# A change to a kernel

A Trainium2 kernel in raw Bass. Each change is traced through the code before it is run; then its result is given, and at the end why.

## The inputs

From the reference program:

~~~python
kernel_name = 'mk_flamingo_gated_d1_seqx_r8_e96fe5'
~~~

The reference program's inputs, by name, type and shape:

~~~text
x: float32 [16, 64, 512]
ctx_1024: float32 [16, 64, 128]
g_xattn: float32 [1]
g_ffn: float32 [1]
L0_xattn_Wq: float32 [64, 64]
L0_xattn_Wk: float32 [64, 64]
L0_xattn_Wv: float32 [64, 64]
L0_xattn_Wskip: float32 [64, 64]
L0_ffn_c1_w: float32 [16, 512]
L0_ffn_c2_w: float32 [1792, 16]
L0_ffn_w1: float32 [1792, 512]
L0_ffn_w2t: float32 [1792, 512]
~~~

## The kernel

This version passes the check below. Parts that the changes do not touch are left out, as marked.

~~~python
import concourse.bass as bass
from concourse import mybir
from contextlib import ExitStack
def flamingo_gated_layer(
    nc: bass.Bass,
    x: bass.AP,
    ctx: bass.AP,
    g_xattn: bass.AP,
    g_ffn: bass.AP,
    Wq: bass.AP,
    Wk: bass.AP,
    Wv: bass.AP,
# ... lines 13 to 18 left out
):
# ... lines 20 to 25 left out
    P = 128
    B, C, N = x.shape
    M = ctx.shape[2]
    R = c1_w.shape[0]
    F = w1.shape[0]
    BLK = 32
    TILES = B * C // P
    PAIR = P // C
    ND = N // P
    NF = F // P
    GF = 4
    GROUPS = [(g, min(GF, NF - g)) for g in range(0, NF, GF)]
    NG = len(GROUPS)
    GW = GF * P
# ... lines 40 to 45 stand in the diff
    w1_rows = w1.rearrange("(k p) n -> p k n", p=P)
    w2_rows = w2t.rearrange("(k p) n -> p k n", p=P)
    c2_rows = c2_w.rearrange("(k p) r -> p k r", p=P)
    stack = ExitStack()
    with stack:
        def sb(name, shape, dt=f32):
            return stack.enter_context(nc.sbuf_tensor(name, shape, dt))
        def bank(name):
            return stack.enter_context(nc.psum_tensor(name, [P, 512], f32))
        def sem(name):
            return stack.enter_context(nc.semaphore(name))
        w1T_hi = sb("w1T_hi", [P, ND, F], f32r)
        w1T_lo = sb("w1T_lo", [P, ND, F], f32r)
        w2_hi = sb("w2_hi", [P, NF, N], f32r)
        w2_lo = sb("w2_lo", [P, NF, N], f32r)
        c2T = sb("c2T", [P, F], f32r)
        c1T_parts = sb("c1T_parts", [P, ND, 2, P // 2 // R, R], f32r)
        G_hi = sb("G_hi", [P, P], f32r)
        G_lo = sb("G_lo", [P, P], f32r)
        WT_hi = sb("WT_hi", [P, 2, P], f32r)
        WT_lo = sb("WT_lo", [P, 2, P], f32r)
        ident = sb("ident", [P, P])
# ... lines 68 to 74 left out
        W_in = sb("W_in", [C, 4, C])
        W_bd = sb("W_bd", [P, 4, P])
        c2_raw = sb("c2_raw", [P, NF, R])
        w2_stage = sb("w2_stage", [P, W2_SLOTS, N])
# ... lines 79 to 83 left out
        rstd1 = sb("rstd1", [P, 1])
        centred = sb("centred", [P, N])
        up = sb("up", [P, N])
        up_hi = sb("up_hi", [P, N], f32r)
        up_lo = sb("up_lo", [P, N], f32r)
        ctx_all = sb("ctx_all", [P, TILES, M])
        ctx_hi = sb("ctx_hi", [P, M], f32r)
        ctx_lo = sb("ctx_lo", [P, M], f32r)
        A_hi = sb("A_hi", [P, PAIR * M], f32r)
        A_lo = sb("A_lo", [P, PAIR * M], f32r)
        v_hi = sb("v_hi", [P, 2 * PAIR, C], f32r)
        v_lo = sb("v_lo", [P, 2 * PAIR, C], f32r)
        neg_max = sb("neg_max", [P, ND * PAIR])
        row_sum = sb("row_sum", [P, ND * PAIR])
        inv_sum = sb("inv_sum", [P, ND * PAIR])
        probs = sb("probs", [P, ND, PAIR, M])
        PT_hi = sb("PT_hi", [P, PAIR, N], f32r)
        PT_lo = sb("PT_lo", [P, PAIR, N], f32r)
        stats2 = sb("stats2", [P, 6])
        mv2 = sb("mv2", [P, 2])
        rstd2 = sb("rstd2", [P, 1])
        xf = sb("xf", [P, N])
        xfT_hi = sb("xfT_hi", [P, ND, P], f32r)
        xfT_lo = sb("xfT_lo", [P, ND, P], f32r)
# ... lines 108 to 110 left out
        first = sb("first", [P, 2, GW], bf16)
        h = sb("h", [P, 2, GW])
        hT_hi = sb("hT_hi", [P, 2, GW], f32r)
# ... lines 114 to 127 stand in the diff
        s_ctx = [sem("ctx0_in"), sem("ctxrest_in")]
        s_w1 = [sem(f"w1_slot{n}_in") for n in range(W1_SLOTS)]
        s_w2 = [sem(f"w2_slot{n}_in") for n in range(W2_SLOTS)]
# ... lines 131 to 135 left out
        wprod_ready = sem("wprod_ready")
        whi_ready = sem("whi_ready")
        wlo_ready = sem("wlo_ready")
        w1_turned = sem("w1_turned")
        w1_hi_ready = sem("w1_hi_ready")
        w1_lo_ready = sem("w1_lo_ready")
# ... lines 142 to 147 stand in the diff
        c2_top_ready = sem("c2_top_ready")
        c2_parts_ready = sem("c2_parts_ready")
        c2_turned = sem("c2_turned")
# ... lines 151 to 156 left out
        rstd1_ready = sem("rstd1_ready")
        up_ready = sem("up_ready")
        up_hi_ready = sem("up_hi_ready")
# ... lines 160 to 165 stand in the diff
        c1_zeroed = sem("c1_zeroed")
        energy_done = sem("energy_done")
        neg_max_ready = sem("neg_max_ready")
        exp_ready = sem("exp_ready")
        inv_sum_ready = sem("inv_sum_ready")
        probs_ready = sem("probs_ready")
        probs_turned = sem("probs_turned")
        PT_hi_ready = sem("PT_hi_ready")
        PT_lo_ready = sem("PT_lo_ready")
# ... lines 175 to 183 left out
        xfT_hi_ready = sem("xfT_hi_ready")
# ... lines 185 to 192 left out
        H_done = sem("H_done")
        h_ready = sem("h_ready")
        h_turned = sem("h_turned")
        hT_hi_ready = sem("hT_hi_ready")
# ... lines 197 to 199 left out
        def wait_past(eng, semaphore, n):
            if not isinstance(n, int) or n > 0:
                eng.wait_ge(semaphore, n)
# ... lines 203 to 208 stand in the diff
            return ap.rearrange("p a b -> p (a b)")
        def chunks(ps):
            return ps[:].rearrange("p (d f) -> p d f", d=ND)
        def at_tile(buf, t):
            return buf[:, bass.ds(t, 1), :].rearrange("p o w -> p (o w)")
        def three_passes(ps, lhs_hi, lhs_lo, rhs_hi, rhs_lo, start=True, stop=True):
# ... lines 215 to 226 stand in the diff
            sp.wait_ge(c1_zeroed, 1)
            sp.dma_start(c1_in[0:R, :], c1_w).then_inc(s_c1, 16)
            def load_w1(k0, k1):
                for k in range(k0, k1):
                    slot = k % W1_SLOTS
                    if k >= W1_SLOTS:
                        sp.wait_ge(w1_turned, k - W1_SLOTS + 1)
                    sp.dma_start(w1_stage[slot], w1_rows[:, k, :]).then_inc(s_w1[slot], 16)
            def load_w2(k0, k1):
                for k in range(k0, k1):
                    slot = k % W2_SLOTS
                    if k >= W2_SLOTS:
                        sp.wait_ge(w2_lo_ready, k - W2_SLOTS + 1)
                    sp.dma_start(w2_stage[:, slot, :], w2_rows[:, k, :]).then_inc(s_w2[slot], 16)
# ... lines 241 to 255 stand in the diff
            sp.wait_ge(s_out, 16 * TILES)
        @block.gpsimd
        def _(pool):
            nc.gpsimd.memset(ident[:], 0.0).then_inc(zeroed, 1)
            nc.gpsimd.memset(minus_half[:], -0.5).then_inc(consts_ready, 1)
            nc.gpsimd.memset(eps[:], EPS).then_inc(consts_ready, 1)
            nc.gpsimd.memset(over_n[:], 1.0 / N).then_inc(consts_ready, 1)
            nc.gpsimd.memset(minus_over_n[:], -1.0 / N).then_inc(consts_ready, 1)
            for buf in (A_hi[:], A_lo[:], v_hi[:], v_lo[:]):
# ... lines 265 to 286 left out
            def up_low(t):
                pool.wait_ge(up_hi_ready, t + 1)
                nc.gpsimd.tensor_tensor(up_lo[:], up[:], up_hi[:].bitcast(f32), ALU.subtract).then_inc(up_lo_ready, 1)
            def normalise(t):
                for half in range(2):
                    pool.wait_ge(inv_sum_ready, t * 2 + half + 1)
                    js = slice(half * ND // 2, (half + 1) * ND // 2)
                    cols = slice(half * ND * PAIR // 2, (half + 1) * ND * PAIR // 2)
                    pr = probs[:, js, :, :].rearrange("p j b m -> p (j b) m")
                    nc.gpsimd.tensor_tensor(pr, pr, inv_sum[:, cols].unsqueeze(2).to_broadcast([P, ND * PAIR // 2, M]),
# ... lines 297 to 323 stand in the diff
            body(0)
            with pool.Fori(1, TILES - 1) as t:
                body(t)
        @block.scalar
        def _(act):
            def centre(t):
                nc.scalar.activation(centred[:], at_tile(rows, t), ACT.Copy, accum_out=x_sum[:]).then_inc(x_sum_ready, 1)
                ctx_high(t)
                act.wait_ge(neg_mean_ready, t + 1)
                nc.scalar.activation(centred[:], centred[:], ACT.Identity, bias=neg_mean[:]).then_inc(centred_ready, 1)
                act.wait_ge(centred_ready, t + 1)
                nc.scalar.activation(up[:], centred[:], ACT.Square, accum_out=square_sum[:]).then_inc(square_sum_ready, 1)
            def norm1(t):
                act.wait_ge(rstd1_ready, t + 1)
                nc.scalar.activation(up[:], centred[:], ACT.Copy, scale=rstd1[:]).then_inc(up_ready, 1)
                act.wait_ge(up_ready, t + 1)
                nc.scalar.activation(up_hi[:], up[:], ACT.Copy).then_inc(up_hi_ready, 1)
            def ctx_high(t):
# ... lines 342 to 354 stand in the diff
                    for jj in range(ND // 2):
                        for b in range(PAIR):
                            j = half * ND // 2 + jj
                            col = j * PAIR + b
                            at = (jj * PAIR + b) * M
                            last = nc.scalar.activation(probs[:, j, b, :], att_ps[half][:, at:at + M], ACT.Exp,
                                                        bias=neg_max[:, col:col + 1],
                                                        accum_out=row_sum[:, col:col + 1])
                    last.then_inc(exp_ready, 1)
            def PT_high(t):
                for b in range(PAIR):
                    act.wait_ge(probs_turned, t * 2 + b + 1)
                    nc.scalar.activation(PT_hi[:, b, :], att_ps[b][:], ACT.Copy).then_inc(PT_hi_ready, 1)
            def xfT_high(t):
                act.wait_ge(xf_turned, t + 1)
                nc.scalar.activation(flat(xfT_hi), xf_bank(t)[:], ACT.Copy).then_inc(xfT_hi_ready, 1)
            def t_high(t):
                act.wait_ge(t_done, t + 1)
                nc.scalar.activation(t_parts[:], inter_ps[0][:, 0:P], ACT.Copy).then_inc(t_hi_ready, 1)
# ... lines 374 to 384 stand in the diff
                    act.wait_ge(s_w2[slot], 16 * (k // W2_SLOTS + 1))
                    nc.scalar.activation(w2_hi[:, k, :], w2_stage[:, slot, :], ACT.Copy).then_inc(w2_hi_ready, 1)
            act.wait_ge(consts_ready, 2)
            nc.scalar.activation(tanh_g[:, 0:1], eps[:], ACT.Tanh).then_inc(tanh_ready, 1)
            act.wait_ge(s_x[0], 16)
            centre(0)
            act.wait_ge(wprod_ready, 1)
# ... lines 392 to 437 stand in the diff
                    w2_high(8, 12)
                hT_high(t, 3)
                xfT_high(t + 1)
# ... lines 441 to 447 stand in the diff
                body(t)
            for g in range(NG):
                hT_high(TILES - 1, g)
        @block.vector
        def _(dve):
            nc.vector.memset(c1_in[:], 0.0).then_inc(c1_zeroed, 1)
# ... lines 454 to 466 stand in the diff
                nc.vector.tensor_reduce(neg_max[:, half * w:(half + 1) * w],
                                        att_ps[half][:].rearrange("p (k m) -> p k m", m=M), AX.X, ALU.max,
                                        negate=True).then_inc(neg_max_ready, 1)
            def inv_sums(t, half):
                w = ND * PAIR // 2
                dve.wait_ge(exp_ready, t * 2 + half + 1)
                nc.vector.reciprocal(inv_sum[:, half * w:(half + 1) * w], row_sum[:, half * w:(half + 1) * w]
                                     ).then_inc(inv_sum_ready, 1)
            def PT_low(t):
                for b in range(PAIR):
                    dve.wait_ge(PT_hi_ready, t * 2 + b + 1)
                    nc.vector.tensor_tensor(PT_lo[:, b, :], att_ps[b][:], PT_hi[:, b, :].bitcast(f32), ALU.subtract
                                            ).then_inc(PT_lo_ready, 1)
            def x2_step(t):
                dve.wait_ge(xattn_done, t + 1)
                nc.vector.scalar_tensor_tensor(at_tile(rows, t), att_ps[0][:], tanh_g[:, 0:1], at_tile(rows, t),
                                               ALU.mult, ALU.add).then_inc(x2_ready, 1)
                dve.wait_ge(consts2_ready, 2)
# ... lines 485 to 489 left out
            def xf_step(t):
                dve.wait_ge(rstd2_ready, t + 1)
                nc.vector.tensor_scalar(xf[:], at_tile(rows, t), mv2[:, 0:1], rstd2[:], ALU.subtract, ALU.mult).then_inc(xf_ready, 1)
            def xfT_low(t):
                dve.wait_ge(xfT_hi_ready, t + 1)
                nc.vector.tensor_tensor(flat(xfT_lo), xf_bank(t)[:], flat(xfT_hi).bitcast(f32), ALU.subtract).then_inc(xfT_lo_ready, 1)
            def t_low(t):
                dve.wait_ge(t_hi_ready, t + 1)
                for rs in (slice(P // 4, P // 2), slice(3 * P // 4, P)):
                    last = nc.vector.tensor_tensor(t_parts[rs, :], inter_ps[0][rs, 0:P], t_parts[rs, :].bitcast(f32), ALU.subtract)
                last.then_inc(t_ready, 1)
            def w1_low(k0, k1):
# ... lines 502 to 508 stand in the diff
                scan(t, g)
            def find_max(t, g):
                w = GROUPS[g][1] * P
                n = t * NG + g
                dve.wait_ge(inter_done, n + 1)
                blocks = inter_ps[g % 2][:, 0:w].rearrange("p (b i) -> p b i", i=BLK)
# ... lines 515 to 519 left out
            def scan(t, g):
# ... lines 521 to 523 left out
                nc.vector.tensor_tensor_scan(first[:, g % 2, 0:w], doubling[:, 0:w], is_max[:, 0:w], 0.0,
                                             ALU.mult, ALU.add).then_inc(first_ready, 1)
            def mask(t, g):
                w = GROUPS[g][1] * P
                n = t * NG + g
                dve.wait_ge(H_done, n + 1)
                dve.wait_ge(first_ready, n + 1)
                nc.vector.scalar_tensor_tensor(h[:, g % 2, 0:w], first[:, g % 2, 0:w], 1.0, H_ps[g % 2][:, 0:w],
                                               ALU.is_equal, ALU.mult).then_inc(h_ready, 1)
# ... lines 533 to 539 stand in the diff
                nc.vector.scalar_tensor_tensor(at_tile(rows, t), ffn_ps[:], tanh_g[:, 1:2], at_tile(rows, t),
# ... lines 541 to 582 stand in the diff
                    result(t - 1)
                mask(t, 0)
                find_max(t, 1)
                AV_low(t + 1)
# ... lines 587 to 610 left out
            t = TILES - 1
# ... lines 612 to 614 left out
            for g in range(NG):
                mask(t, g)
                hT_low(t, g)
                if g + 2 < NG:
                    choose(t, g + 2)
# ... lines 620 to 632 stand in the diff
                    cs = slice(j % 2 * PAIR * M, (j % 2 + 1) * PAIR * M)
                    last = three_passes(att_ps[j // 2][:, cs], up_hi[:, js], up_lo[:, js], A_hi[:], A_lo[:])
# ... lines 635 to 646 stand in the diff
                    pe.wait_ge(PT_lo_ready, t * 2 + b + 1)
                    vs = slice(PAIR * b, PAIR * (b + 1))
                    last = three_passes(att_ps[0][:], flat2(v_hi[:, vs, :]), flat2(v_lo[:, vs, :]), PT_hi[:, b, :], PT_lo[:, b, :],
                                        False, b == PAIR - 1)
                last.then_inc(xattn_done, 1)
            def turn_xf(t):
                pe.wait_ge(xf_ready, t + 1)
                for d in range(ND):
                    last = nc.tensor.transpose(xf_bank(t)[:, d * P:(d + 1) * P], xf[:, d * P:(d + 1) * P], ident[:])
                last.then_inc(xf_turned, 1)
            def low_rank(t):
                pe.wait_ge(xfT_lo_ready, t + 1)
                for d in range(ND):
                    c1 = c1T_parts[:, d, :, :, :].rearrange("p a b r -> p (a b r)")
                    nc.tensor.matmul(inter_ps[0][:, 0:P], c1, xfT_hi[:, d, :], start=d == 0, stop=False)
                    last = nc.tensor.matmul(inter_ps[0][:, 0:P], c1, xfT_lo[:, d, :], start=False, stop=d == ND - 1)
                last.then_inc(t_done, 1)
            def inter(t, g):
                k0, n = GROUPS[g]
                if g == 0:
                    pe.wait_ge(t_ready, t + 1)
                if g >= 2:
# ... lines 669 to 690 stand in the diff
                ks = range(n) if part is None else range(part * n // 2, (part + 1) * n // 2)
                if ks[0] == 0:
                    pe.wait_ge(hT_lo_ready, t * NG + g + 1)
                    pe.wait_ge(w2_lo_ready, k0 + n)
                for k in ks:
                    fs = slice(k * P, (k + 1) * P)
                    last = three_passes(ffn_ps[:], hT_hi[:, g % 2, fs], hT_lo[:, g % 2, fs], w2_hi[:, k0 + k, :], w2_lo[:, k0 + k, :],
                                        k0 + k == 0, k0 + k == NF - 1)
                if k0 + ks[-1] == NF - 1:
                    last.then_inc(ffn_done, 1)
            def turn_w1(k0, k1):
# ... lines 702 to 763 stand in the diff
                down(t, 0)
                H(t, 2)
                turn_probs(t + 1)
                turn_h(t, 2)
                H(t, 3)
                xattn(t + 1)
                down(t, 1)
                turn_h(t, 3)
                down(t, 2, 0)
                turn_xf(t + 1)
                down(t, 2, 1)
                low_rank(t + 1)
                down(t, 3)
            body(0)
            with pe.Fori(1, TILES - 1) as t:
                body(t)
            t = TILES - 1
            inter(t, 0)
# ... lines 782 to 793 stand in the diff
    import numpy as np
    import concourse.bacc as bacc
# ... lines 796 to 807 left out
~~~

## The check

Each version is built for the chip and then run in the instruction-level simulator with its race detector on. The run must end, and the outputs must be finite and agree with the reference within bounds. A version can fail by a data race, a semaphore race, a deadlock, NaN or inf, wrong values, a read of memory that it has not written, or a refusal by the build. The simulator fills memory that was never written with NaN and refuses most reads of bytes that still belong to an earlier tile. The race detector takes semaphore waits and drains, with what follows from them, as order. Queue order serves between TensorE's matmuls and transposes, except in the row-tile case below; on another engine it does not order a compute instruction's write after an earlier compute instruction's read, whatever the distance. It also counts as data races, when nothing orders them, two engines on one PSUM bank and 32-partition quadrant, reads included; two matmuls from different row tiles of one tiling mode into one bank and quadrant; and two Pool instructions in which different Q7 cores both read or both write the same 16 partitions, the cores being counted from each operand's start partition. A wait on an engine's compute instruction covers its earlier compute instructions. Most reads of SBUF or PSUM bytes last written under another tensor's name are refused, padding included.

## Change 1, to the kernel above

~~~diff
--- before.py
+++ after.py
@@ -40,6 +40,7 @@
     EPS = 1e-5
     W1_SLOTS = TILES
     W2_SLOTS = 4
+    W2_POOL = 4
     x_rows = x.rearrange("(t b) c n -> (b c) t n", b=PAIR)
     out_rows = out.rearrange("(t b) c n -> (b c) t n", b=PAIR)
     ctx_rows = ctx.rearrange("(t b) c m -> (b c) t m", b=PAIR)
@@ -114,14 +115,16 @@
         hT_lo = sb("hT_lo", [P, 2, GW], f32r)
         c1_in = xf
         w1_stage = [rows[:, 2 + n, :] for n in range(TILES - 2)] + [h[:, n, :] for n in range(2)]
-        c2_parts = w2_stage[:].rearrange("p a b -> p (a b)")[:, 0:NF * P].rearrange("p (k a s r) -> p k a s r", a=P // 2 // R, s=2, r=R)
+        c2_parts = w2_hi[:, NF // 2:, :].rearrange("p a b -> p (a b)")[:, 0:NF * P].rearrange("p (k a s r) -> p k a s r", a=P // 2 // R, s=2, r=R)
         inter_ps = [bank("inter0"), bank("inter1")]
         H_ps = [bank("H0"), bank("H1")]
         turn_ps = bank("turn")
         ffn_ps = bank("ffn")
         att_ps = [bank("att0"), bank("att1")]
+        w1_banks = 3 * [H_ps[0], H_ps[1], turn_ps] + [H_ps[1], turn_ps, att_ps[1], H_ps[1], turn_ps]
         s_x = [sem("x0_in"), sem("x1_in"), sem("xrest_in")]
-        s_W = sem("W_in_in")
+        s_KQ = sem("Wk_Wq_in")
+        s_VS = sem("Wv_Wskip_in")
         s_c1 = sem("c1_in")
         s_c2 = sem("c2_in")
         s_g = sem("gates_in")
@@ -142,6 +145,7 @@
         W_bd_ready = sem("W_bd_ready")
         w2_hi_ready = sem("w2_hi_ready")
         w2_lo_ready = sem("w2_lo_ready")
+        w2_pool_hi_ready = sem("w2_pool_hi_ready")
         c1_turned = sem("c1_turned")
         c1_hi_ready = sem("c1_hi_ready")
         c1_lo_ready = sem("c1_lo_ready")
@@ -160,6 +164,9 @@
         up_lo_ready = sem("up_lo_ready")
         ctx_hi_ready = sem("ctx_hi_ready")
         ctx_lo_ready = sem("ctx_lo_ready")
+        A0_done = sem("A0_done")
+        A0_hi_ready = sem("A0_hi_ready")
+        A0_lo_ready = sem("A0_lo_ready")
         AV_done = sem("AV_done")
         AV_hi_ready = sem("AV_hi_ready")
         AV_lo_ready = sem("AV_lo_ready")
@@ -203,6 +210,12 @@
         CONSTS = 8
         def xf_bank(t):
             return ffn_ps if isinstance(t, int) and t == 0 else H_ps[0]
+        def v_ps(t):
+            return ffn_ps[:, 0:M] if isinstance(t, int) and t == 0 else att_ps[0][:, M:2 * M]
+        def h_turn_bank(t, g):
+            if isinstance(t, int) and t == TILES - 1:
+                return [turn_ps, att_ps[0], att_ps[1], turn_ps][g]
+            return turn_ps
         def flat(buf):
             return buf[:].rearrange("p a b -> p (a b)")
         def flat2(ap):
@@ -215,12 +228,13 @@
             nc.tensor.matmul(ps, lhs_hi, rhs_hi, start=start, stop=False)
             nc.tensor.matmul(ps, lhs_hi, rhs_lo, start=False, stop=False)
             return nc.tensor.matmul(ps, lhs_lo, rhs_hi, start=False, stop=stop)
+        c1_turned_rep = inter_ps[0][:, 0:ND * R].rearrange("p (d r) -> p d r", r=R).unsqueeze(2).to_broadcast([P, ND, P // 2 // R, R])
         block = stack.enter_context(nc.Block())
         @block.sync
         def _(sp):
             sp.dma_start(rows[:, 0, :], x_rows[:, 0, :]).then_inc(s_x[0], 16)
             for n, w in enumerate((Wk, Wq, Wv, Wskip)):
-                sp.dma_start(W_in[:, n, :], w).then_inc(s_W, 16)
+                sp.dma_start(W_in[:, n, :], w).then_inc(s_KQ if n < 2 else s_VS, 16)
                 if n == 1:
                     sp.dma_start(ctx_all[:, 0, :], ctx_rows[:, 0, :]).then_inc(s_ctx[0], 16)
             sp.dma_start(c2_raw[:], c2_rows).then_inc(s_c2, 16)
@@ -241,15 +255,16 @@
             load_w1(0, W1_SLOTS)
             sp.dma_start(gates[:, 0:1], g_xattn.unsqueeze(0).to_broadcast([P, 1])).then_inc(s_g, 16)
             sp.dma_start(gates[:, 1:2], g_ffn.unsqueeze(0).to_broadcast([P, 1])).then_inc(s_g, 16)
-            load_w1(W1_SLOTS, NF)
-            sp.wait_ge(c2_turned, NG)
             load_w2(0, W2_SLOTS)
             sp.dma_start(rows[:, 1, :], x_rows[:, 1, :]).then_inc(s_x[1], 16)
             sp.dma_start(ctx_all[:, 1:, :], ctx_rows[:, 1:, :]).then_inc(s_ctx[1], 16)
-            load_w2(W2_SLOTS, 2 * W2_SLOTS)
+            load_w1(8, 11)
+            load_w2(4, 6)
+            load_w1(11, NF)
+            load_w2(6, 8)
             sp.wait_ge(w1_turned, NF)
             sp.dma_start(rows[:, 2:, :], x_rows[:, 2:, :]).then_inc(s_x[2], 16)
-            load_w2(2 * W2_SLOTS, NF)
+            load_w2(8, NF)
             with sp.Fori(0, TILES) as t:
                 sp.wait_ge(out_ready, t + 1)
                 sp.dma_start(out_rows[:, bass.ds(t, 1), :], rows[:, bass.ds(t, 1), :]).then_inc(s_out, 16)
@@ -297,27 +312,36 @@
                                             ALU.mult).then_inc(probs_ready, 1)
             def w2_low(k0, k1):
                 for k in range(k0, k1):
-                    pool.wait_ge(w2_hi_ready, k + 1)
+                    if k < W2_POOL:
+                        pool.wait_ge(s_w2[k], 16)
+                        nc.gpsimd.tensor_copy(w2_hi[:, k, :], w2_stage[:, k, :]).then_inc(w2_pool_hi_ready, 1)
+                        pool.wait_ge(w2_pool_hi_ready, k + 1)
+                    else:
+                        pool.wait_ge(w2_hi_ready, k - W2_POOL + 1)
                     nc.gpsimd.tensor_tensor(w2_lo[:, k, :], w2_stage[:, k % W2_SLOTS, :], w2_hi[:, k, :].bitcast(f32),
                                             ALU.subtract).then_inc(w2_lo_ready, 1)
             pool.wait_ge(consts_ready, CONSTS)
             mean1(0)
             ctx_low(0)
             rstd1_step(0)
-            up_low(0)
-            normalise(0)
+            pool.wait_ge(s_c2, 16)
+            nc.gpsimd.tensor_copy(c2_parts[:, :, :, 0, :], c2_raw[:].unsqueeze(2).to_broadcast([P, NF, P // 2 // R, R])
+                                  ).then_inc(c2_parts_ready, 1)
+            pool.wait_ge(c2_parts_ready, 1)
+            nc.gpsimd.tensor_tensor(c2_parts[:, :, :, 1, :], c2_raw[:].unsqueeze(2).to_broadcast([P, NF, P // 2 // R, R]),
+                                    c2_parts[:, :, :, 0, :].bitcast(f32), ALU.subtract).then_inc(c2_parts_ready, 1)
+            w2_low(0, W2_POOL)
             rstd2_step(0)
-            w2_low(0, 4)
             def body(t):
                 ctx_low(t + 1)
                 mean1(t + 1)
                 rstd1_step(t + 1)
                 up_low(t + 1)
                 if isinstance(t, int):
-                    w2_low(4, 6)
+                    w2_low(4, 8)
                 normalise(t + 1)
                 if isinstance(t, int):
-                    w2_low(6, 12)
+                    w2_low(8, 12)
                 rstd2_step(t + 1)
                 if isinstance(t, int):
                     w2_low(12, NF)
@@ -342,13 +366,18 @@
                 if isinstance(t, int):
                     act.wait_ge(s_ctx[min(t, 1)], 16)
                 nc.scalar.activation(ctx_hi[:], at_tile(ctx_all, t), ACT.Copy).then_inc(ctx_hi_ready, 1)
+            def A_high():
+                for b in range(PAIR):
+                    rs = slice(b * C, (b + 1) * C)
+                    last = nc.scalar.activation(A_hi[rs, b * M:(b + 1) * M], att_ps[0][rs, 0:M], ACT.Copy)
+                return last
+            def v_high(t):
+                nc.scalar.activation(v_hi[:, 0:2 * PAIR:PAIR + 1, :], v_ps(t).rearrange("p (b c) -> p b c", b=PAIR),
+                                     ACT.Copy).then_inc(AV_hi_ready, 1)
             def AV_high(t):
                 act.wait_ge(AV_done, t + 1)
-                for b in range(PAIR):
-                    rs = slice(b * C, (b + 1) * C)
-                    nc.scalar.activation(A_hi[rs, b * M:(b + 1) * M], att_ps[0][rs, 0:M], ACT.Copy)
-                nc.scalar.activation(v_hi[:, 0:2 * PAIR:PAIR + 1, :], att_ps[0][:, M:2 * M].rearrange("p (b c) -> p b c", b=PAIR),
-                                     ACT.Copy).then_inc(AV_hi_ready, 1)
+                A_high()
+                v_high(t)
             def exps(t):
                 for half in range(2):
                     act.wait_ge(neg_max_ready, t * 2 + half + 1)
@@ -374,11 +403,11 @@
             def hT_high(t, g):
                 w = GROUPS[g][1] * P
                 act.wait_ge(h_turned, t * NG + g + 1)
-                nc.scalar.activation(hT_hi[:, g % 2, 0:w], turn_ps[:, 0:w], ACT.Relu).then_inc(hT_hi_ready, 1)
+                nc.scalar.activation(hT_hi[:, g % 2, 0:w], h_turn_bank(t, g)[:, 0:w], ACT.Relu).then_inc(hT_hi_ready, 1)
             def w1_high(k0, k1):
                 for k in range(k0, k1):
                     act.wait_ge(w1_turned, k + 1)
-                    nc.scalar.activation(w1T_hi[:, :, k * P:(k + 1) * P], chunks(H_ps[k % 2]), ACT.Copy).then_inc(w1_hi_ready, 1)
+                    nc.scalar.activation(w1T_hi[:, :, k * P:(k + 1) * P], chunks(w1_banks[k]), ACT.Copy).then_inc(w1_hi_ready, 1)
             def w2_high(k0, k1):
                 for k in range(k0, k1):
                     slot = k % W2_SLOTS
@@ -392,46 +421,55 @@
             nc.scalar.activation(G_hi[:], H_ps[0][:, 0:P], ACT.Copy, scale=float(C) ** -0.5).then_inc(whi_ready, 1)
             act.wait_ge(wprod_ready, 2)
             nc.scalar.activation(flat(WT_hi), H_ps[1][:, 0:2 * P], ACT.Copy).then_inc(whi_ready, 1)
-            norm1(0)
             act.wait_ge(consts_ready, CONSTS)
-            AV_high(0)
-            act.wait_ge(c1_turned, 1)
-            c1_turned_rep = turn_ps[:, 0:ND * R].rearrange("p (d r) -> p d r", r=R).unsqueeze(2).to_broadcast([P, ND, P // 2 // R, R])
-            nc.scalar.activation(c1T_parts[:, :, 0, :, :], c1_turned_rep, ACT.Copy).then_inc(c1_hi_ready, 1)
+            act.wait_ge(rstd1_ready, 1)
+            nc.scalar.activation(up_hi[:], centred[:], ACT.Copy, scale=rstd1[:]).then_inc(up_hi_ready, 1)
+            act.wait_ge(A0_done, 1)
+            A_high().then_inc(A0_hi_ready, 1)
+            act.wait_ge(AV_done, 1)
+            v_high(0)
             def c2_copy(g):
                 k0, n = GROUPS[g]
                 act.wait_ge(c2_turned, g + 1)
                 nc.scalar.activation(c2T[:, k0 * P:(k0 + n) * P], inter_ps[g % 2][:, 0:n * P], ACT.Copy).then_inc(c2_ready, 1)
-            c2_copy(0)
-            c2_copy(1)
             w1_high(0, 2)
             exps(0)
-            c2_copy(2)
-            c2_copy(3)
-            w1_high(2, 6)
+            act.wait_ge(c1_turned, 1)
+            nc.scalar.activation(c1T_parts[:, :, 0, :, :], c1_turned_rep, ACT.Copy).then_inc(c1_hi_ready, 1)
+            w1_high(2, 4)
             PT_high(0)
-            w1_high(6, 8)
+            c2_copy(0)
+            w1_high(4, 6)
             act.wait_ge(s_g, 16 * 2)
             act.wait_ge(tanh_ready, 1)
             nc.scalar.activation(tanh_g[:], gates[:], ACT.Tanh).then_inc(tanh_ready, 1)
-            w1_high(8, 12)
+            c2_copy(1)
+            c2_copy(2)
+            c2_copy(3)
+            w1_high(6, 8)
+            act.wait_ge(s_x[1], 16)
+            centre(1)
             xfT_high(0)
-            w2_high(0, 2)
+            w1_high(8, 10)
             t_high(0)
+            w1_high(10, 12)
+            norm1(1)
             w1_high(12, NF)
-            w2_high(2, 4)
             def body(t):
                 first_tile = isinstance(t, int)
-                centre(t + 1)
-                norm1(t + 1)
+                if not first_tile:
+                    centre(t + 1)
+                    norm1(t + 1)
                 AV_high(t + 1)
+                if first_tile:
+                    w2_high(4, 6)
                 hT_high(t, 0)
                 if first_tile:
-                    w2_high(4, 6)
+                    w2_high(6, 7)
                 hT_high(t, 1)
                 exps(t + 1)
                 if first_tile:
-                    w2_high(6, 8)
+                    w2_high(7, 8)
                 PT_high(t + 1)
                 hT_high(t, 2)
                 if first_tile:
@@ -441,7 +479,6 @@
                 if first_tile:
                     w2_high(12, NF)
                 t_high(t + 1)
-            act.wait_ge(s_x[1], 16)
             body(0)
             act.wait_ge(s_x[2], 16)
             with act.Fori(1, TILES - 1) as t:
@@ -454,13 +491,18 @@
             nc.vector.memset(doubling[:], 2.0).then_inc(consts2_ready, 1)
             dve.wait_ge(consts2_ready, 1)
             nc.vector.memset(doubling[:].rearrange("p (b i) -> p b i", i=BLK)[:, :, 0:1], 0.0).then_inc(consts2_ready, 1)
+            def A_low():
+                for b in range(PAIR):
+                    rs, cs = slice(b * C, (b + 1) * C), slice(b * M, (b + 1) * M)
+                    last = nc.vector.tensor_tensor(A_lo[rs, cs], att_ps[0][rs, 0:M], A_hi[rs, cs].bitcast(f32), ALU.subtract)
+                return last
+            def v_low(t):
+                nc.vector.tensor_tensor(v_lo[:, 0:2 * PAIR:PAIR + 1, :], v_ps(t).rearrange("p (b c) -> p b c", b=PAIR),
+                                        v_hi[:, 0:2 * PAIR:PAIR + 1, :].bitcast(f32), ALU.subtract).then_inc(AV_lo_ready, 1)
             def AV_low(t):
                 dve.wait_ge(AV_hi_ready, t + 1)
-                for b in range(PAIR):
-                    rs, cs = slice(b * C, (b + 1) * C), slice(b * M, (b + 1) * M)
-                    nc.vector.tensor_tensor(A_lo[rs, cs], att_ps[0][rs, 0:M], A_hi[rs, cs].bitcast(f32), ALU.subtract)
-                nc.vector.tensor_tensor(v_lo[:, 0:2 * PAIR:PAIR + 1, :], att_ps[0][:, M:2 * M].rearrange("p (b c) -> p b c", b=PAIR),
-                                        v_hi[:, 0:2 * PAIR:PAIR + 1, :].bitcast(f32), ALU.subtract).then_inc(AV_lo_ready, 1)
+                A_low()
+                v_low(t)
             def row_max(t, half):
                 w = ND * PAIR // 2
                 dve.wait_ge(energy_done, t * 2 + half + 1)
@@ -502,7 +544,7 @@
                 for k in range(k0, k1):
                     ks = slice(k * P, (k + 1) * P)
                     dve.wait_ge(w1_hi_ready, k + 1)
-                    nc.vector.tensor_tensor(w1T_lo[:, :, ks], chunks(H_ps[k % 2]), w1T_hi[:, :, ks].bitcast(f32), ALU.subtract
+                    nc.vector.tensor_tensor(w1T_lo[:, :, ks], chunks(w1_banks[k]), w1T_hi[:, :, ks].bitcast(f32), ALU.subtract
                                             ).then_inc(w1_lo_ready, 1)
             def choose(t, g):
                 find_max(t, g)
@@ -533,7 +575,7 @@
             def hT_low(t, g):
                 w = GROUPS[g][1] * P
                 dve.wait_ge(hT_hi_ready, t * NG + g + 1)
-                nc.vector.scalar_tensor_tensor(hT_lo[:, g % 2, 0:w], turn_ps[:, 0:w], 0.0, hT_hi[:, g % 2, 0:w].bitcast(f32),
+                nc.vector.scalar_tensor_tensor(hT_lo[:, g % 2, 0:w], h_turn_bank(t, g)[:, 0:w], 0.0, hT_hi[:, g % 2, 0:w].bitcast(f32),
                                                ALU.max, ALU.subtract).then_inc(hT_lo_ready, 1)
             def result(t):
                 dve.wait_ge(ffn_done, t + 1)
@@ -541,42 +583,52 @@
                                                ALU.mult, ALU.add).then_inc(out_ready, 1)
             nc.vector.memset(W_bd[:], 0.0).then_inc(consts2_ready, 1)
             dve.wait_ge(consts2_ready, 3)
-            dve.wait_ge(s_W, 16 * 4)
-            for b in range(PAIR):
-                nc.vector.tensor_copy(W_bd[b * C:(b + 1) * C, :, b * C:(b + 1) * C], W_in[:]).then_inc(W_bd_ready, 1)
-            dve.wait_ge(s_c2, 16)
-            nc.vector.tensor_copy(c2_parts[:, :, :, 0, :].bitcast(f32r), c2_raw[:].unsqueeze(2).to_broadcast([P, NF, P // 2 // R, R])
-                                  ).then_inc(c2_parts_ready, 1)
-            dve.wait_ge(c2_parts_ready, 1)
-            nc.vector.tensor_tensor(c2_parts[:, :, :, 1, :], c2_raw[:].unsqueeze(2).to_broadcast([P, NF, P // 2 // R, R]),
-                                    c2_parts[:, :, :, 0, :], ALU.subtract).then_inc(c2_parts_ready, 1)
+            for n, s_pair in ((0, s_KQ), (2, s_VS)):
+                dve.wait_ge(s_pair, 16 * 2)
+                for b in range(PAIR):
+                    last = nc.vector.tensor_copy(W_bd[b * C:(b + 1) * C, n:n + 2, b * C:(b + 1) * C], W_in[:, n:n + 2, :])
+                last.then_inc(W_bd_ready, 1)
             dve.wait_ge(whi_ready, 1)
             nc.vector.scalar_tensor_tensor(G_lo[:], H_ps[0][:, 0:P], float(C) ** -0.5, G_hi[:].bitcast(f32),
                                            ALU.mult, ALU.subtract).then_inc(wlo_ready, 1)
             dve.wait_ge(whi_ready, 2)
             nc.vector.tensor_tensor(flat(WT_lo), H_ps[1][:, 0:2 * P], flat(WT_hi).bitcast(f32), ALU.subtract).then_inc(wlo_ready, 1)
             dve.wait_ge(consts_ready, CONSTS)
-            AV_low(0)
-            dve.wait_ge(c1_hi_ready, 1)
-            c1_turned_rep = turn_ps[:, 0:ND * R].rearrange("p (d r) -> p d r", r=R).unsqueeze(2).to_broadcast([P, ND, P // 2 // R, R])
-            nc.vector.tensor_tensor(c1T_parts[:, :, 1, :, :], c1_turned_rep, c1T_parts[:, :, 0, :, :].bitcast(f32),
-                                    ALU.subtract).then_inc(c1_lo_ready, 1)
+            dve.wait_ge(rstd1_ready, 1)
+            nc.vector.tensor_scalar(up[:], centred[:], rstd1[:], None, ALU.mult).then_inc(up_ready, 1)
+            dve.wait_ge(up_ready, 1)
+            dve.wait_ge(up_hi_ready, 1)
+            nc.vector.tensor_tensor(up_lo[:], up[:], up_hi[:].bitcast(f32), ALU.subtract).then_inc(up_lo_ready, 1)
+            dve.wait_ge(A0_hi_ready, 1)
+            A_low().then_inc(A0_lo_ready, 1)
+            dve.wait_ge(AV_hi_ready, 1)
+            v_low(0)
             w1_low(0, 2)
             row_max(0, 0)
             row_max(0, 1)
-            inv_sums(0, 0)
-            inv_sums(0, 1)
-            w1_low(2, 6)
+            for half in range(2):
+                inv_sums(0, half)
+                js = slice(half * ND // 2, (half + 1) * ND // 2)
+                cols = slice(half * ND * PAIR // 2, (half + 1) * ND * PAIR // 2)
+                pr = probs[:, js, :, :].rearrange("p j b m -> p (j b) m")
+                dve.wait_ge(inv_sum_ready, half + 1)
+                nc.vector.tensor_tensor(pr, pr, inv_sum[:, cols].unsqueeze(2).to_broadcast([P, ND * PAIR // 2, M]),
+                                        ALU.mult).then_inc(probs_ready, 1)
+            dve.wait_ge(c1_hi_ready, 1)
+            nc.vector.tensor_tensor(c1T_parts[:, :, 1, :, :], c1_turned_rep, c1T_parts[:, :, 0, :, :].bitcast(f32),
+                                    ALU.subtract).then_inc(c1_lo_ready, 1)
+            w1_low(2, 4)
             PT_low(0)
-            w1_low(6, 8)
+            w1_low(4, 6)
             dve.wait_ge(tanh_ready, 2)
             x2_step(0)
+            w1_low(6, 7)
+            xf_step(0)
+            w1_low(7, 8)
+            xfT_low(0)
             w1_low(8, 10)
-            xf_step(0)
-            w1_low(10, 12)
-            xfT_low(0)
             t_low(0)
-            w1_low(12, NF)
+            w1_low(10, NF)
             def body(t):
                 choose(t, 0)
                 if not isinstance(t, int):
@@ -620,13 +672,20 @@
             result(t)
         @block.tensor
         def _(pe):
+            def A():
+                return three_passes(att_ps[0][:, 0:M], G_hi[:], G_lo[:], ctx_hi[:], ctx_lo[:])
+            def v(t):
+                three_passes(v_ps(t), ctx_hi[:], ctx_lo[:], WT_hi[:, 0, :], WT_lo[:, 0, :]).then_inc(AV_done, 1)
             def AV(t):
                 pe.wait_ge(ctx_lo_ready, t + 1)
                 wait_past(pe, x2_ready, t)
-                three_passes(att_ps[0][:, 0:M], G_hi[:], G_lo[:], ctx_hi[:], ctx_lo[:])
-                three_passes(att_ps[0][:, M:2 * M], ctx_hi[:], ctx_lo[:], WT_hi[:, 0, :], WT_lo[:, 0, :]).then_inc(AV_done, 1)
+                A()
+                v(t)
             def energy(t):
-                pe.wait_ge(AV_lo_ready, t + 1)
+                if isinstance(t, int) and t == 0:
+                    pe.wait_ge(A0_lo_ready, 1)
+                else:
+                    pe.wait_ge(AV_lo_ready, t + 1)
                 pe.wait_ge(up_lo_ready, t + 1)
                 for j in range(ND):
                     js = slice(j * P, (j + 1) * P)
@@ -635,12 +694,16 @@
                     if j % 2:
                         last.then_inc(energy_done, 1)
             def turn_probs(t):
-                pe.wait_ge(probs_ready, t * 2 + 2)
-                for b in range(PAIR):
-                    for j in range(ND):
-                        last = nc.tensor.transpose(att_ps[b][:, j * P:(j + 1) * P], probs[:, j, b, :], ident[:])
-                    last.then_inc(probs_turned, 1)
+                for half in range(2):
+                    pe.wait_ge(probs_ready, t * 2 + half + 1)
+                    for b in range(PAIR):
+                        for j in range(half * ND // 2, (half + 1) * ND // 2):
+                            last = nc.tensor.transpose(att_ps[b][:, j * P:(j + 1) * P], probs[:, j, b, :], ident[:])
+                        if half == 1:
+                            last.then_inc(probs_turned, 1)
             def xattn(t):
+                if isinstance(t, int) and t == 0:
+                    pe.wait_ge(AV_lo_ready, 1)
                 pe.wait_ge(PT_lo_ready, t * 2 + 1)
                 three_passes(att_ps[0][:], WT_hi[:, 1, :], WT_lo[:, 1, :], up_hi[:], up_lo[:], True, False)
                 for b in range(PAIR):
@@ -669,22 +732,27 @@
                     pe.wait_ge(is_max_ready, t * NG + g - 1)
                 nc.tensor.matmul(inter_ps[g % 2][:, 0:n * P], t_parts[:], c2T[:, k0 * P:(k0 + n) * P],
                                  start=True, stop=True).then_inc(inter_done, 1)
-            def H(t, g):
+            def H(t, g, part=None):
                 k0, n = GROUPS[g]
                 fs = slice(k0 * P, (k0 + n) * P)
+                ps = H_ps[g % 2][:, 0:n * P]
                 if g >= 2:
                     pe.wait_ge(h_ready, t * NG + g - 1)
-                for d in range(ND):
-                    last = three_passes(H_ps[g % 2][:, 0:n * P], xfT_hi[:, d, :], xfT_lo[:, d, :], w1T_hi[:, d, fs], w1T_lo[:, d, fs],
-                                        d == 0, d == ND - 1)
-                last.then_inc(H_done, 1)
+                if part != 1:
+                    for d in range(ND):
+                        nc.tensor.matmul(ps, xfT_hi[:, d, :], w1T_hi[:, d, fs], start=d == 0, stop=False)
+                        nc.tensor.matmul(ps, xfT_hi[:, d, :], w1T_lo[:, d, fs], start=False, stop=False)
+                if part != 0:
+                    for d in range(ND):
+                        last = nc.tensor.matmul(ps, xfT_lo[:, d, :], w1T_hi[:, d, fs], start=False, stop=d == ND - 1)
+                    last.then_inc(H_done, 1)
             def turn_h(t, g):
                 pe.wait_ge(h_ready, t * NG + g + 1)
-                if g >= 1:
+                if g >= 1 and h_turn_bank(t, g) is h_turn_bank(t, g - 1):
                     pe.wait_ge(hT_lo_ready, t * NG + g)
                 for k in range(GROUPS[g][1]):
                     ks = slice(k * P, (k + 1) * P)
-                    last = nc.tensor.transpose(turn_ps[:, ks], h[:, g % 2, ks], ident[:])
+                    last = nc.tensor.transpose(h_turn_bank(t, g)[:, ks], h[:, g % 2, ks], ident[:])
                 last.then_inc(h_turned, 1)
             def down(t, g, part=None):
                 k0, n = GROUPS[g]
@@ -702,62 +770,78 @@
                 for k in range(k0, k1):
                     slot = k % W1_SLOTS
                     pe.wait_ge(s_w1[slot], 16 * (k // W1_SLOTS + 1))
-                    if k >= 2:
-                        pe.wait_ge(w1_lo_ready, k - 1)
+                    before = [j for j in range(k) if w1_banks[j] is w1_banks[k]]
+                    if before:
+                        pe.wait_ge(w1_lo_ready, before[-1] + 1)
                     for d in range(ND):
-                        last = nc.tensor.transpose(H_ps[k % 2][:, d * P:(d + 1) * P], w1_stage[slot][:, d * P:(d + 1) * P], ident[:])
+                        last = nc.tensor.transpose(w1_banks[k][:, d * P:(d + 1) * P], w1_stage[slot][:, d * P:(d + 1) * P], ident[:])
                     last.then_inc(w1_turned, 1)
             pe.wait_ge(ident_ready, 1)
+            pe.wait_ge(W_bd_ready, 1)
+            nc.tensor.matmul(H_ps[0][:, 0:P], W_bd[:, 0, :], W_bd[:, 1, :], start=True, stop=True).then_inc(wprod_ready, 1)
             pe.wait_ge(W_bd_ready, 2)
-            nc.tensor.matmul(H_ps[0][:, 0:P], W_bd[:, 0, :], W_bd[:, 1, :], start=True, stop=True).then_inc(wprod_ready, 1)
             for n in range(2):
                 last = nc.tensor.transpose(H_ps[1][:, n * P:(n + 1) * P], W_bd[:, 2 + n, :], ident[:])
             last.then_inc(wprod_ready, 1)
+            pe.wait_ge(ctx_lo_ready, 1)
+            pe.wait_ge(wlo_ready, 1)
+            A().then_inc(A0_done, 1)
             pe.wait_ge(wlo_ready, 2)
-            AV(0)
-            pe.wait_ge(s_c1, 16)
-            for d in range(ND):
-                last = nc.tensor.matmul(turn_ps[:, d * R:(d + 1) * R], c1_in[:, d * P:(d + 1) * P], ident[:, 0:R], start=True, stop=True)
-            last.then_inc(c1_turned, 1)
+            v(0)
+            def turn_c1():
+                pe.wait_ge(s_c1, 16)
+                for d in range(ND):
+                    last = nc.tensor.matmul(inter_ps[0][:, d * R:(d + 1) * R], c1_in[:, d * P:(d + 1) * P], ident[:, 0:R], start=True, stop=True)
+                last.then_inc(c1_turned, 1)
             def turn_c2(g):
                 k0, n = GROUPS[g]
+                if g == 0:
+                    pe.wait_ge(c2_parts_ready, 2)
+                    pe.wait_ge(c1_lo_ready, 1)
                 if g >= 2:
                     pe.wait_ge(c2_ready, g - 1)
                 for k in range(n):
                     last = nc.tensor.transpose(inter_ps[g % 2][:, k * P:(k + 1) * P],
-                                               c2_parts[:, k0 + k, :, :, :].rearrange("p a s r -> p (a s r)"), ident[:])
+                                               c2_parts[:, k0 + k, :, :, :].rearrange("p a s r -> p (a s r)").bitcast(f32), ident[:])
                 last.then_inc(c2_turned, 1)
-            pe.wait_ge(c2_parts_ready, 2)
+            turn_w1(0, 2)
+            energy(0)
+            turn_c1()
+            turn_w1(2, 4)
+            turn_probs(0)
+            turn_w1(4, 6)
             turn_c2(0)
             turn_c2(1)
-            turn_w1(0, 2)
-            energy(0)
+            xattn(0)
             turn_c2(2)
             turn_c2(3)
-            turn_w1(2, 6)
-            turn_probs(0)
-            turn_w1(6, 8)
-            xattn(0)
-            turn_w1(8, 12)
+            turn_w1(6, 9)
             turn_xf(0)
+            turn_w1(9, 12)
+            pe.wait_ge(w1_lo_ready, 7)
+            pe.wait_ge(xfT_hi_ready, 1)
+            H(0, 0, 0)
             pe.wait_ge(c1_lo_ready, 1)
             pe.wait_ge(c2_ready, NG)
             low_rank(0)
+            H(0, 0, 1)
             turn_w1(12, NF)
-            pe.wait_ge(w1_lo_ready, NF)
             def body(t):
-                if isinstance(t, int):
-                    H(t, 0)
-                    inter(t, 0)
-                    inter(t, 1)
-                else:
-                    inter(t, 0)
-                    inter(t, 1)
+                first_tile = isinstance(t, int)
+                inter(t, 0)
+                inter(t, 1)
+                if not first_tile:
                     H(t, 0)
                 AV(t + 1)
+                if first_tile:
+                    pe.wait_ge(w1_lo_ready, 13)
+                    H(t, 1)
                 inter(t, 2)
+                if first_tile:
+                    pe.wait_ge(w1_lo_ready, NF)
                 turn_h(t, 0)
-                H(t, 1)
+                if not first_tile:
+                    H(t, 1)
                 energy(t + 1)
                 turn_h(t, 1)
                 inter(t, 3)
@@ -782,12 +866,18 @@
             inter(t, 1)
             H(t, 0)
             H(t, 1)
-            for g in range(NG):
-                turn_h(t, g)
-                if g + 2 < NG:
-                    inter(t, g + 2)
-                    H(t, g + 2)
-                down(t, g)
+            turn_h(t, 0)
+            inter(t, 2)
+            H(t, 2)
+            turn_h(t, 1)
+            inter(t, 3)
+            down(t, 0)
+            H(t, 3)
+            turn_h(t, 2)
+            down(t, 1)
+            turn_h(t, 3)
+            down(t, 2)
+            down(t, 3)
 _INS = ['x', 'ctx_1024', 'g_xattn', 'g_ffn', 'L0_xattn_Wq', 'L0_xattn_Wk', 'L0_xattn_Wv', 'L0_xattn_Wskip',
         'L0_ffn_c1_w', 'L0_ffn_c2_w', 'L0_ffn_w1', 'L0_ffn_w2t']
 def kernel(**inputs):
~~~

### Trace

1. Hunks in order.
- Constant `W2_POOL`.
- `c2_parts` moves from `w2_stage` to `w2_hi[:, NF // 2:, :]`; `w1_banks` is new; `s_W` splits into `s_KQ` and `s_VS`.
- New semaphores: `w2_pool_hi_ready`, `A0_done`, `A0_hi_ready`, `A0_lo_ready`.
- Helpers `v_ps` and `h_turn_bank`; `c1_turned_rep` now on `inter_ps[0]`.
- SP: loads of w1, w2 and rows are reordered and the wait on `c2_turned` goes.
- Pool: builds `c2_parts` and `w2_hi` 0..3; drops `up_low(0)` and `normalise(0)`.
- ACT: A and v are split, `up_hi` is made directly from `centred`, `centre(1)` and `norm1(1)` move into the prologue.
- DVE: W_bd by pairs, `up`, `up_lo` and probs of tile 0, w1 low parts reordered.
- PE: A/v split, `turn_probs` by halves, H in two parts, w1 turns over more banks, a new tail.

2. Sizes. `load_w1(0, W1_SLOTS)` followed by `load_w1(8, 11)` gives TILES = 8. `w1_banks` has 9 + 5 = 14 entries, so NF = 14 fits, with groups of 4, 4, 4, 2 and NG = 4. The helpers use ND = 4, PAIR = 2, C = 64, M = 128, N = 512.

3. `c2_parts` covers 14·128 = 1792 elements from `w2_hi` row 7: rows 7, 8, 9 and half of 10. Could `w2_high` overwrite them too early? The first such write is `w2_high(7, 8)` in ACT's `body(0)`. ACT has then passed `act.wait_ge(c2_turned, g + 1)` with g = 3, so all reads by PE are over. Pool writes only rows 0..3. The Pool operands are SBUF only, with three free dims. Closed.

4. W_bd. DVE waits `s_pair` for 32 and copies planes n, n+1 for both b; the increment is on the second copy. PE needs planes 0 and 1 at count 1, planes 2 and 3 at count 2. Each DMA pair is awaited at its full total. Closed.

5. w1 banks. k = 0, 1 go to H0, H1 after `pe.wait_ge(wlo_ready, 2)`, which covers G and WT. k = 2 opens `turn_ps`. k = 6 on H0 waits w1_lo 4; k = 9 on H1 waits 8; k = 10 on turn waits 9; k = 11 on att1 has no `before`, but `xattn(0)` waited `PT_lo_ready` 2, so att1's reads are over. k = 12 waits 10, k = 13 waits 11. H(0,0,0) on H0 waits `w1_lo_ready` 7, past k = 6. `energy(1)` writes att1 after `w1_lo_ready` 13. Closed.

6. Could the prologue deadlock? ACT's `centre(1)` needs Pool's `mean1(1)`, behind `rstd2_step(0)`, behind DVE's `x2_step(0)`. That needs `w1_low(4, 6)`, `tanh_ready` 2 and `xattn_done` 1. ACT has issued `w1_high(4, 6)` and the tanh; PE reaches `xattn(0)` after `turn_c2(1)`, fed by Pool's early `c2_parts` and DVE's c1 part. No cycle. SP's `load_w2(4, 6)` needs w2_lo 1, 2, which Pool gives in `w2_low(0, W2_POOL)` before `rstd2_step(0)`.

7. `v_ps(0)` is `ffn_ps`. `turn_xf(0)` writes it after `xattn(0)`, which waits `AV_lo_ready` 1. Closed. `up_lo` for tile 1 waits `up_hi_ready` 2, from ACT's `norm1(1)` after `xfT_high(0)`, hence after `xattn(0)`. Closed.

8. `turn_probs`, halved. The writes at half 0:
`pe.wait_ge(probs_ready, t * 2 + half + 1)`, then for b = 0 and b = 1, j = 0, 1: `nc.tensor.transpose(att_ps[b][:, j * P:(j + 1) * P], ...)`. So with `probs_ready` ≥ 1 at t = 0, PE writes `att_ps[0]` columns 0..255 and also `att_ps[1]` columns 0..255.
What is in `att_ps[1]` then? `energy` writes `att_ps[j // 2][:, cs]`, so j = 2, 3 fill att1. Its readers are DVE's `row_max(0, 1)` and ACT's half-1 `exps`, which reads `att_ps[half][:, at:at + M]`. Is that exp read over when `probs_ready` is 1?

9. The chain behind count 1 on tile 0: ACT's exps half 0 gives `exp_ready` 1; DVE's `inv_sums(0, 0)` waits `exp_ready` 1; DVE multiplies half 0 and increments `probs_ready`. DVE has issued `row_max(0, 1)` earlier, so that read is covered. ACT's half-1 exps give `exp_ready` 2, awaited only in `inv_sums(0, 1)`, which lies after the first `probs_ready` increment. Nothing in the chain covers them.

10. Does another PE wait cover them? Between `energy(0)` and `turn_probs(0)` PE runs `turn_c1()` (wait `s_c1`) and `turn_w1(2, 4)`: k = 2 has no `before`, k = 3 waits `w1_lo_ready` 1, given by `w1_low(0, 2)` before `row_max`. All of these precede exps half 1. ACT's increments after `exps(0)` (`c1_hi_ready`, w1_hi 3) are not awaited by PE, directly or through DVE, before half 0 of `turn_probs(0)`. The removed wait `t * 2 + 2` had covered both halves of the exps.

11. So PE writes bank att1 on all quadrants while ACT's four half-1 activations may still read it, in the same bytes. The Trainium skill's PSUM page names a TensorE write with a ScalarE read on one bank and quadrant as a collision, with no arbitration. The overwritten columns would also put transposed probabilities where energies are due.

12. Remaining places. `h_turn_bank` uses att0 and att1 only on tile 7, after `x2_step(7)` and `PT_low(7)`, on which `low_rank(7)` depends. `H` in parts keeps one start on H0, and `low_rank` between the parts uses inter0. The two engines incrementing `up_ready`, `up_lo_ready` and `probs_ready` are ordered by the energy and exps chain.

13. Weighing: the only fault found is the missing order between exps half 1 and the half-0 transposes into `att_ps[1]`. It is absent on any schedule, already on tile 0, and a detector that follows waits should report it before any value comparison. The forecast is a data race on a PSUM bank.

Verdict before the run: it fails with a data race (chance of passing: 4 in 100).

### Result

The version failed with a data race.

~~~text
PsumBankConflict: PSUM bank conflict (core 0): PE WRITE(att1) and the earlier Activation READ(att1) both use PSUM bank 7, partitions 0-31, and nothing orders them: the earlier instruction is Activation instruction #21 and engine PE is only synchronized with Activation instructions through #17.
Prior Instruction I-303 : ACT Activation out=[dt.float32@probs_set+896:[[1024, 128], [1, 128]], dt.float32@row_sum_set+7:[[8, 128], [1, 1]]] in=[dt.float32@att1_set+384:[[512, 128], [1, 128]], dt.float32@neg_max_set+7:[[8, 128], [1, 1]], 1, 0] func=ActivationFunctionType.Exp  update:S[exp_ready]++1
Current Instruction I-891 :  PE Matmult out=[dt.float32@att1_set:[[512, 128], [1, 128]]] in=[dt.float32@ident_set:[[128, 128], [1, 128]], dt.float32@probs_set+128:[[1024, 128], [1, 128]]] start_tensor_calc=True stop_tensor_calc=True is_transpose=True tile_size=(128, 128) tile_position=(0, 0) 
~~~

## Trying a fix

Steps 8 to 11 found this fault. Activation #21, I-303, is the last half-1 exp (`att1` from column 384, `neg_max` column 7); PE is ordered only through #17, and I-891 is the half-0, b = 1 transpose. Bank b needs `exp_ready` t * 2 + b + 1.

~~~diff
--- before.py
+++ after.py
@@ -699,4 +699,5 @@
                     for b in range(PAIR):
                         for j in range(half * ND // 2, (half + 1) * ND // 2):
+                            pe.wait_ge(exp_ready, t * 2 + b + 1)
                             last = nc.tensor.transpose(att_ps[b][:, j * P:(j + 1) * P], probs[:, j, b, :], ident[:])
                         if half == 1:
~~~

`exp_ready` t * 2 + 2 follows all half-1 exps, which follow `row_max(t, 1)`, so both readers of `att_ps[1]` are covered on every tile, while b = 0 still starts after half 0. No cycle arises: `probs_ready` t * 2 + 2 already depended on those exps. The next tile's exps need a later `energy`, so the count is not raced. The remaining risk is another fault in the reordered prologue or tail that this one hid. Chance of passing: 85 in 100.

The patched version passed the check.

The pass confirms that order between the half-1 exps and the half-0 transposes into `att_ps[1]` was what the check lacked; the patched version was not run on a chip. The patch cures the fault. It gives up part of the overlap: only the b = 0 transposes of half 0 can precede the half-1 exps. The wait repeats for every j; once before `for j in range(...)` would do. That placement was not run.

## Why change 1 failed

The deciding rule, in the message and in the Trainium skill's PSUM page, is that two engines may not use one bank and quadrant with nothing ordering them, whether or not their bytes overlap. Before the change, one wait for `t * 2 + 2` stood ahead of all transposes. On a chip an overlap raises `PSUM_COLLISION` and spoils reads, and the transposes could replace energies before their exp. That overlap was not run on a chip here.

The trace in hindsight. The forecast was right. Steps 8 to 10 decided it and hold. One clause of step 11 is too wide: all four half-1 activations read the bank, but only the two with jj = 0 read columns 0..255, the bytes that the half-0 transposes write. The reported pair shares no bytes, only the bank and quadrant. Recounted and correct: the w1 bank waits 1, 4, 8, 9, 10 and 11, and the 1792 elements of `c2_parts` from row 7 of `w2_hi`. Step 6 rests partly on the unprinted bodies of `mean1` and `rstd2_step`. The patched version keeps the rest of the change, so the check accepts the prologue order, the `c2_parts` move and the bank list.

To carry over. When one wait for a whole result is split into waits for its halves, list which PSUM banks and quadrants each half's writes touch, and check that the earlier count, or some other wait, also covers every pending read or write of them by another engine.
